# A change to a kernel

A Trainium2 kernel in raw Bass. Each change is traced through the code before it is run; then its result is given, and at the end why.

## The inputs

From the reference program:

~~~python
kernel_name = 'mk_macaron_d1_jaxref_r4_67c260'
~~~

The reference program's inputs, by name, type and shape:

~~~text
L0_attn_x: float32 [8, 1024, 256]
L0_attn_ln_g: float32 [256]
L0_attn_ln_b: float32 [256]
L0_attn_h1_w1: float32 [256, 1024]
L0_attn_h1_b1: float32 [1024]
L0_attn_h1_w2: float32 [1024, 256]
L0_attn_h1_b2: float32 [256]
L0_attn_h2_w1: float32 [256, 1024]
L0_attn_h2_b1: float32 [1024]
L0_attn_h2_w2: float32 [1024, 256]
L0_attn_h2_b2: float32 [256]
L0_attn_fm_w1: float32 [256, 1024]
L0_attn_fm_b1: float32 [1024]
L0_attn_fm_w2: float32 [1024, 256]
L0_attn_fm_b2: float32 [256]
L0_ffn_rms_w: float32 [256]
L0_ffn_gate_w: float32 [64, 256]
L0_ffn_w13: float32 [64, 256, 256]
L0_ffn_w2: float32 [64, 128, 256]
L0_ffn_sw_gate: float32 [256, 128]
L0_ffn_sw_up: float32 [256, 128]
L0_ffn_sw_down: float32 [128, 256]
~~~

## The kernel

This version passes the check below. Parts that the changes do not touch are left out, as marked.

~~~python
from contextlib import ExitStack
import concourse.bass as bass
import numpy as np
from concourse import mybir
fp32 = mybir.dt.float32
bf16 = mybir.dt.bfloat16
u32 = mybir.dt.uint32
ALU = mybir.AluOpType
ACT = mybir.ActivationFunctionType
AX = mybir.AxisListType
ds = bass.ds
P = 128
D = 256
KD = D // P
SEQS, SEQ = 8, 1024
TOKENS = SEQS * SEQ
TILES = TOKENS // P
GT = 4
GROUPS = TILES // GT
GW = GT * P
# ... lines 21 to 26 stand in the diff
        self.eng, self.sem, self.passed = eng, sem, passed
        self.total, self.n, self.first = 0, 0, 0
    def enter(self, i, per):
        self.first, self.n, self.per = self.total + i * per, 0, per
    def leave(self, times):
        assert self.n == self.per, (self.n, self.per)
        self.total, self.n, self.first = self.total + times * self.per, 0, self.total + times * self.per
# ... lines 34 to 37 left out
    def settle(self):
        self.eng.wait_ge(self.sem, self.first + self.n)
    def settle_alone(self):
        hold(self.eng, self.sem, self.first + self.n, self.passed)
# ... lines 42 to 47 left out
def rows(ap, g, tiles=GT):
    v = ap.rearrange("(g t p) n -> g p t n", t=tiles, p=P)
    return v[ds(g, 1), :, :, :].rearrange("a p t n -> p (a t) n")
class Semaphores:
    def __init__(self, nc, outer):
        self.nc, self.outer = nc, outer
        self.free, self.taken, self.spent, self.late, self.made = [], [], [], [], 0
    def take(self, gathers, late):
# ... lines 56 to 60 left out
        if gathers:
            self.made += 1
            return self.outer.enter_context(self.nc.semaphore(f"gathers{self.made}"))
# ... lines 64 to 78 left out
        self.free, self.spent, self.late = self.free + self.spent, [], []
# ... lines 80 to 83 left out
class Kit:
    def __init__(self, nc, ctx, outer, tag):
        self.nc, self.ctx, self.outer, self.tag = nc, ctx, outer, tag
    def sb(self, name, shape, dt=fp32):
        return self.ctx.enter_context(self.nc.sbuf_tensor(f"{self.tag}_{name}", shape, dt))
    def ps(self, name, shape, dt=fp32):
        return self.ctx.enter_context(self.nc.psum_tensor(f"{self.tag}_{name}", shape, dt))
    def sem(self, name, gathers=False, late=False):
        return self.outer.take(gathers, late)
# ... lines 93 to 103 left out
        self.xg, self.w13, self.w2 = tiles("xg", [P, CH, D]), tiles("w13", [P, KD, 2 * INNER]), tiles("w2", [P, D])
# ... lines 105 to 110 left out
def dispatch(nc, outer, tag, consts, routing, x, w, xn_d, base_d, home, early):
    RX, RN, RB, F = 6, 4, 5, 2
    with ExitStack() as ctx:
        kit = Kit(nc, ctx, outer, tag)
        sb, ps, sem = kit.sb, kit.ps, kit.sem
# ... lines 116 to 120 left out
        xn = [sb(f"xn{s}", [P, GT, D]) for s in range(RN)]
        base = [sb(f"base{s}", [P, GT, D]) for s in range(RB)]
# ... lines 123 to 132 left out
        chosen = [sb(f"chosen{s}", [P, 2, GT, EXPERTS], bf16) for s in range(F)]
        either = [sb(f"either{s}", [P, GT, EXPERTS], bf16) for s in range(F)]
        before = [sb(f"before{s}", [P, GT, EXPERTS], bf16) for s in range(F)]
# ... lines 136 to 139 left out
        gap_all, late = sb("gap_all", [P, TILES]), sb("late", [P, 2, TILES])
# ... lines 141 to 143 left out
        ps_t = [ps(f"ps_t{k}", [P, GW]) for k in range(KD)]
# ... lines 145 to 205 left out
        def _(pool):
# ... lines 207 to 256 left out
            for e in range(early.GATHERED):
                for part in range(CH):
                    pool.indirect_dma_start(
                        out=early.xg[e][:, part, :], out_offset=None, in_=xn_d,
                        in_offset=bass.IndirectOffsetOnAxis(ap=routing["lists"][:, e, part:part + 1], axis=0),
# ... lines 262 to 495 left out
def experts(nc, outer, tag, consts, routing, w, xn_d, y_d, home, early):
    R, F, X = 4, 2, 3
    fr = mybir.dt.float32r
    with ExitStack() as ctx:
        kit = Kit(nc, ctx, outer, tag)
        sb, ps, sem = kit.sb, kit.ps, kit.sem
        w13, w2, xg = early.w13, early.w2, early.xg
# ... lines 503 to 508 left out
        ps_t = [ps(f"ps_t{s}", [P, KD, CAP]) for s in range(F)]
# ... lines 510 to 550 left out
        def _(pool):
            outer.next_stage(pool)
            for e in range(early.GATHERED, EXPERTS):
                if e >= R:
                    pool.wait_ge(turned, e - R + 1)
                for c in range(CH):
                    pool.indirect_dma_start(
                        out=xg[e % R][:, c, :], out_offset=None, in_=xn_d,
                        in_offset=bass.IndirectOffsetOnAxis(ap=routing["lists"][:, e, c:c + 1], axis=0),
# ... lines 560 to 684 left out
class Home:
# ... lines 686 to 688 left out
        sb, sem = self.kit.sb, self.kit.sem
        self.room = sb("room", [P, 6, self.ROOM])
# ... lines 691 to 696 left out
    def load(self, sp):
        w = self.w
        for n in range(6):
            name = ("h1", "h2", "fm")[n // 2] + ("_w1", "_w2")[n % 2]
            form, size = (("(k p) f -> p k f", KD), ("(c p) d -> p c d", 1024 // P))[n % 2]
            sp.dma_start(self.room[:, n, :].rearrange("p (a b) -> p a b", a=size), w[name].rearrange(form, p=P)).then_inc(self.loaded[n], 16)
# ... lines 703 to 716 left out
    def round(self, act, n):
        act.wait_ge(self.loaded[n], 16)
        act.activation(self.part(n, 0), self.room[:, n, :], ACT.Copy).then_inc(self.rounded, 1)
# ... lines 720 to 726 stand in the diff
    H1, H2, FM = range(3)
    PER = 3 * FC
    HALVES = GROUPS
# ... lines 730 to 772 left out
    with ExitStack() as ctx:
        kit = Kit(nc, ctx, outer, tag)
        sb, ps, sem = kit.sb, kit.ps, kit.sem
        w1, w2, b1, b2 = home.w1, home.w2, home.b1, home.b2
        g_row, b_row, b2_row = home.g_row, home.b_row, home.b2_row
        room = home.room[:, :, :].rearrange("p n a -> p (n a)")
        n_t = [sb(f"n_t_{part}", [P, KD, GW], fr) for part in "hl"]
        m_t = [sb(f"m_t_{part}", [P, KD, GW], fr) for part in "hl"]
        hid_pair = [sb(f"hid{s}", [P, 2, GW], fr) for s in range(PARTS)]
        hid = [[pair[:, part, :] for part in range(2)] for pair in hid_pair]
        over_hid = [nc.alloc_sbuf_tensor_at(f"final_total{11 + s}", [P, GT, D], fp32, offset=nc.sbuf_base - 2 * 4 * 2 * GW + s * 4 * 2 * GW) for s in range(2)]
        gelu = [sb(f"gelu{s}", [P, GW]) for s in range(GELUS)]
        proj = room[:, 4096:6144].rearrange("p (m k n) -> p m k n", m=2, k=KD)
        w2_rows = sb("w2_rows", [P, GT, D])
        scores = sb("scores", [P, 2, CW + P])
        state = [sb(f"state{s}", [P, KD, D]) for s in range(2)]
# ... lines 789 to 795 stand in the diff
        u_eps, u_r1, p_eps, p_r1 = [sb(f"small{k}", [P, GT]) for k in range(4)]
        x_under, x_root, o_under = [sb(f"{c}", [P, 2, GT]) for c in ("x_under", "x_root", "o_under")]
        x_r1, x_rr = x_root[:, 0, :], x_root[:, 1, :]
# ... lines 799 to 816 stand in the diff
        work = [ps(f"work{s}", [P, GW]) for s in range(2)]
        def split_up(flat, first, count, size, form, **sizes):
            return [flat[:, first + s * size:first + (s + 1) * size].rearrange(form, **sizes) for s in range(count)]
        def flat(tile, form):
            return tile[:, :, :].rearrange(form)
# ... lines 822 to 833 stand in the diff
        ps_y = [bank[:, :].rearrange("p (c d) -> p c d", c=CH) for bank in (acc[1], acc[2])]
        at = [home.weights_at]
        def over(name, shape):
            size = 4 * int(np.prod(shape[1:]))
            at[0] += size
            assert at[0] <= home.weights_at + 6 * 16384
            return nc.alloc_sbuf_tensor_at(f"final_{name}", shape, fp32, offset=at[0] - size)
        FR, FY, FF, FE, FS = 13, 4, 2, 4, 4
        sw_gate, sw_up, sw_down = over("sw_gate", [P, KD, INNER]), over("sw_up", [P, KD, INNER]), over("sw_down", [P, D])
        total = [over(f"total{s}", [P, GT, D]) for s in range(6)]
# ... lines 844 to 852 stand in the diff
        f_silu, f_hidden = [[over(f"{name}{s}", [P, GW]) for s in range(FF)] for name in ("silu", "hidden")]
        f_gate, f_up = [ring[0], ring[2]], [ring[1], acc[0]]
        f_down = [bank[:, :].rearrange("p (t d) -> p t d", t=2) for bank in (acc[1], acc[2])]
        def slot(g):
            return (g if g < FE else g - FE) % FF
        halves_due = [2] + [3 if i < 8 else 2 for i in range(GROUPS - FE - 1)]
# ... lines 859 to 864 left out
        def over_by(g):
            if g < FE:
# ... lines 867 to 877 stand in the diff
            return zn[:, j % 2, 0, :, :]
        def n_of(j):
            return zn[:, j % 2, 1, :, :]
        early_state, late_state = [t_rows[:, 2 * c:2 * c + 2, :] for c in range(2)]
# ... lines 882 to 885 left out
        base_loaded = [sem(f"base_loaded{s}") for s in range(XR)]
# ... lines 887 to 903 stand in the diff
        y_rows_loaded, out_stored = [sem(f"y_rows_loaded{s}") for s in range(FY)], [sem(f"out_stored{s}") for s in range(FS)]
        odds_ready, f_step, f_scaled, halved = sem("odds_ready", late=True), sem("f_step", late=True), sem("f_scaled", late=True), sem("halved", late=True)
        last_weighed = sem("last_weighed", late=True)
        f_normed, f_turned, xf_t_ready, sw_weighed = sem("f_normed", late=True), sem("f_turned", late=True), sem("xf_t_ready", late=True), sem("sw_weighed")
# ... lines 908 to 925 left out
        def scattered(sems, h):
            return sems[h % 2], 16 * 2 * GT * (h // 2 + 1)
# ... lines 928 to 934 left out
        def _(sp):
            FILLS = 16
            SPAN = SLOTS // FILLS // P
            def load_base(j):
                if j >= XR:
                    sp.wait_ge(x_stored[j % XR], 16 * (j // XR))
                sp.dma_start(x1_of(j), rows(base_d, j)).then_inc(base_loaded[j % XR], 16)
            def store(j):
# ... lines 943 to 958 stand in the diff
                if e >= WR:
# ... lines 960 to 964 left out
                sp.dma_start(e_w2[e % WR], w["w2"][e, :, :]).then_inc(e_w2_loaded[e % WR], 16)
# ... lines 966 to 971 stand in the diff
                if 2 <= j:
                    store(j - 2)
                    if j + 2 < HALVES:
# ... lines 975 to 981 stand in the diff
            sp.wait_ge(x_stored[(HALVES - 3) % XR], 16 * (HALVES // XR))
            def load_total(g):
                if g >= FR:
                    sp.wait_ge(out_stored[(g - FR) % FS], 16 * ((g - FR) // FS + 1))
                sp.dma_start(total_of(g), rows(base1_d, g)).then_inc(total_landed(g)[0], 16)
            def store_out(g):
# ... lines 988 to 993 left out
                sp.dma_start(rows(out, g), total_of(g)).then_inc(out_stored[g % FS], 16)
# ... lines 995 to 1004 left out
            for h in (HALVES - 2, HALVES - 1):
                sp.wait_ge(*scattered(xs_scattered, h))
            for e in range(YR):
                load_slots(e)
            sp.wait_ge(y2_zeroed, 16 * FILLS)
            def load_y_rows(g):
                if g >= FY:
# ... lines 1012 to 1028 stand in the diff
                    sp.wait_ge(hid_used, item(HALVES, FC - 1) + 1)
                    load_total(FE)
                    load_total(FE + 1)
                if EXPERTS - 12 <= e < EXPERTS and (EXPERTS - e) % 2 == 0:
                    load_total(FE + 2 + (e - (EXPERTS - 12)) // 2)
                if e == EXPERTS - 1:
                    load_total(FR - 1)
            for s in range(OR):
                sp.wait_ge(y_stored[s], 16 * CH * (EXPERTS // OR))
# ... lines 1038 to 1048 left out
        def _(pool):
            outer.next_stage(pool)
            steps = 0
            def gather(j):
                if j:
                    pool.wait_ge(added, 8 * j)
                for t in range(GT):
                    for k in range(2):
                        pool.indirect_dma_start(
                            out=ye[:, t, k, :], out_offset=None, in_=y_d,
                            in_offset=bass.IndirectOffsetOnAxis(ap=routing["slots"][:, j * GT + t, k:k + 1], axis=0),
                        ).then_inc(rows_loaded if j else first_rows[t], 16)
            def scales(j, of, var, eps, r1, ready, last):
# ... lines 1062 to 1066 left out
                pool.tensor_tensor(r1[:, :], eps[:, :], consts["minus_half"][:, 0:GT], ALU.pow).then_inc(ready if last else pool_step, 1)
                steps += not last
            def first_roots():
                pool.wait_ge(x_ready, 2)
                for a in (1, 0):
                    pool.tensor_tensor(x_root[:, a, :], x_under[:, a, :], consts["minus_half"][:, 0:GT], ALU.pow).then_inc(x_scales, 1)
            def row_roots(j):
                pool.wait_ge(x_ready, 2 * (j + 1))
                pool.tensor_tensor(x_root[:, :, :], x_under[:, :, :], consts["minus_half"][:, :].rearrange("p (a t) -> p a t", a=2), ALU.pow).then_inc(x_scales, 1)
            def out_roots(h):
                pool.wait_ge(o_ready, 2 * (h + 1))
                pool.tensor_tensor(affine[:, 0:2, h * GT:(h + 1) * GT], o_under[:, :, :], consts["minus_half"][:, :].rearrange("p (a t) -> p a t", a=2), ALU.pow).then_inc(o_rooted, 1)
# ... lines 1079 to 1084 stand in the diff
                for t in range(GT):
                    dst = before[:, t, :] if t < GT - 1 else carry[(h + 1) % 2][:, :]
                    src = before[:, t - 1, :] if t else carry[h % 2][:, :]
                    if t:
# ... lines 1089 to 1095 stand in the diff
                    pool.wait_ge(last_weighed, GT)
                if h == 0:
                    pool.wait_ge(xs_zeroed, 16 * 16)
# ... lines 1099 to 1116 stand in the diff
                pool.wait_ge(z_ready, GT * (j + 1))
                for t in range(GT):
# ... lines 1119 to 1124 left out
            def mask(j):
                for c in range(2):
                    pool.wait_ge(scores_out, 2 * j + c + 1)
                    for lo, _, _ in score_blocks(j, c):
                        tile = scores[:, c, lo:lo + P]
# ... lines 1130 to 1140 stand in the diff
            for j in range(HALVES):
                h = j - 2
# ... lines 1143 to 1156 left out
                if h >= 0:
                    scatter_rows(h)
# ... lines 1159 to 1182 stand in the diff
                        in_=y[e % OR][:, c, :], in_offset=None,
                    ).then_inc(y_stored[e % OR], 16)
            for s in range(OR):
                pool.wait_ge(y_stored[s], 16 * CH * (EXPERTS // OR))
            for g in range(GROUPS - 1):
                t = GT - 1
                first, second, row = y_rows[g % FY][:, 0, t, :], y_rows[g % FY][:, 1, t, :], total_of(g)[:, t, :]
                pool.wait_ge(odds_ready, 1 + 2 * (g + 1))
                pool.tensor_tensor(first, first, second, ALU.add).then_inc(last_weighed, 1)
                pool.wait_ge(last_weighed, GT + 2 * g + 1)
                pool.wait_ge(f_shared, 2 * (g + 1))
                pool.tensor_tensor(row, row, first, ALU.add).then_inc(last_weighed, 1)
        @block.scalar
        def _(act):
            act.activation(table_in[:, :], consts["partition"][:, :], ACT.Gelu)
            def turned_hi(j, what, dst, ready):
                for k in range(KD):
                    act.wait_ge(work_full[k], work_use(k, j, what) + 1)
                    act.activation(dst[0][:, k, :], work[k][:, :], ACT.Copy).then_inc(ready, 1)
# ... lines 1202 to 1273 left out
            def f_copy_turned(g):
                if over_by(g):
                    act.wait_ge(f_gate_up_ready, over_by(g))
                for k in range(KD):
                    act.wait_ge(f_turned, g + 1)
                    act.activation(xf_t[slot(g)][:, k, :], f_turned_in(g)[k][:, :], ACT.Copy).then_inc(xf_t_ready, 1)
# ... lines 1280 to 1348 left out
            for e in range(EXPERTS):
# ... lines 1350 to 1357 left out
                n = e - (EXPERTS - 14)
                if 0 <= n < 2 * GT:
# ... lines 1360 to 1367 stand in the diff
                    act.wait_ge(halved, 2)
                    act.wait_ge(y_rows_loaded[g % FY], 2 * 16 * (g // FY + 1))
# ... lines 1370 to 1375 stand in the diff
            f_silu_of(FE + 1)
            f_copy_turned(FE + 2)
            for t in range(GT):
                f_normalise(FE + 3, t)
            weigh_rows(0, groups_by(1))
            for g in range(FE + 1, GROUPS):
                if g + 2 < GROUPS:
                    f_copy_turned(g + 2)
# ... lines 1384 to 1390 left out
        def _(dve):
            def add_first(j):
# ... lines 1393 to 1395 left out
                for t in range(GT):
                    dve.scalar_tensor_tensor(x1[:, t, :], ye[:, t, 0, :], routing["halves"][:, j * GT + t, 0:1], x1[:, t, :], ALU.mult, ALU.add).then_inc(added, 1)
            def add_second(j):
                x1 = x1_of(j)
                for t in range(GT):
                    dve.wait_ge(added, 8 * j + t + 1)
                    dve.scalar_tensor_tensor(x1[:, t, :], ye[:, t, 1, :], routing["halves"][:, j * GT + t, 1:2], x1[:, t, :], ALU.mult, ALU.add).then_inc(added, 1)
# ... lines 1403 to 1434 left out
            def choose(j):
# ... lines 1436 to 1443 left out
                dve.tensor_tensor(gap_all[:, h * GT:(h + 1) * GT], top8[:, :, 1], top8[:, :, 0], ALU.subtract).then_inc(gap_done, 1)
                dve.wait_ge(index_done, GT * (h + 1))
# ... lines 1446 to 1453 stand in the diff
                    expert[:, :, :].unsqueeze(3).broadcast_to(full), ALU.is_equal).then_inc(chosen_done, 1)
                dve.wait_ge(chosen_done, h + 1)
                dve.tensor_tensor(either[:, :, :], chosen[:, 0, :, :], chosen[:, 1, :, :], ALU.add).then_inc(either_ready, 1)
            def places(j):
                h = j - 2
                counts_before = work[0][:, 0:GT * EXPERTS].rearrange("p (t e) -> p t e", t=GT)
                dve.wait_ge(work_full[0], work_use(0, j, PLACES) + 1)
                dve.tensor_tensor(place_in, chosen[:, :, :, :], counts_before.unsqueeze(1).broadcast_to([P, 2, GT, EXPERTS]), ALU.mult).then_inc(place_in_done, 1)
# ... lines 1462 to 1495 stand in the diff
                dve.wait_ge(x_scales, j + 2)
                for t in range(GT):
# ... lines 1498 to 1513 left out
            def residual_first(j):
                dve.wait_ge(u_scales, j + 1)
                for t in range(GT):
                    dve.scalar_tensor_tensor(t_rows[:, t, :], t_rows[:, t, :], u_mv[:, t, 0:1], g_row[:, :], ALU.subtract, ALU.mult).then_inc(t_step, 1)
            def residual_second(j):
                dve.wait_ge(sums_done, 12 * (j + 1))
                for t in range(GT):
                    dve.wait_ge(t_step, 16 * j + t + 1)
                    dve.scalar_tensor_tensor(t_rows[:, t, :], t_rows[:, t, :], u_r1[:, t:t + 1], z_of(j)[:, t, :], ALU.mult, ALU.add).then_inc(t_step, 1)
# ... lines 1523 to 1567 left out
            def add_state(j, n):
# ... lines 1569 to 1573 left out
                dst, src = state_after(j, n), work[bank][:, :].rearrange("p (k d) -> p k d", k=KD)
# ... lines 1575 to 1720 left out
            def f_add_rows(g, part, rows_first):
                xs, ys, tiles = total_of(g), y_rows[g % FY], (2 * part, 2 * part + 1) if part == 0 or g == GROUPS - 1 else (2 * part,)
                dve.wait_ge(y_rows_loaded[g % FY], 2 * 16 * (g // FY + 1))
# ... lines 1724 to 1747 left out
            def split_weights(e):
                dve.wait_ge(we_rounded, e + 1)
                if e >= EF:
                    dve.wait_ge(gate_up_ready, e - EF + 1)
                dve.tensor_tensor(w13_lo[e % EF], e_w13[e % WR], w13_hi[e % EF].bitcast(fp32), ALU.subtract).then_inc(we_split, 1)
            def split_rows(e):
                dve.wait_ge(xe_rounded, e + 1)
# ... lines 1755 to 1760 stand in the diff
                    dve.wait_ge(y_ready, e - EF + 1)
                dve.tensor_tensor(e_hidden[e % EF], e_silu[e % EF], ps_gu[e % EF][:, 1, :], ALU.mult).then_inc(hidden_ready, 1)
            out_scales(last)
            split_weights(0)
            for t in range(GT):
                dve.wait_ge(normed, GT * last + t + 1)
                dve.tensor_tensor(xn_of(last)[:, t, :], xn_of(last)[:, t, :], rms_w[:, :], ALU.mult).then_inc(last_weighed, 1)
# ... lines 1768 to 1772 left out
            for t in range(GT):
                dst = before[:, t, :] if t < GT - 1 else carry[(last + 1) % 2][:, :]
# ... lines 1775 to 1777 left out
                dve.tensor_tensor(dst, src, either[:, t, :], ALU.add).then_inc(counted, 1)
# ... lines 1779 to 1815 left out
        def _(pe):
# ... lines 1817 to 2031 left out
            def f_gate_up(g):
                pe.wait_ge(xf_t_ready, KD * (g + 1))
                if over_by(g):
                    pe.wait_ge(f_hidden_ready, over_by(g))
                for wt, dst in ((sw_gate, f_gate[slot(g)]), (sw_up, f_up[slot(g)])):
                    for k in range(KD):
                        last = pe.matmul(dst[:, :], wt[:, k, :], xf_t[slot(g)][:, k, :], start=(k == 0), stop=(k == KD - 1))
                last.then_inc(f_gate_up_ready, 1)
# ... lines 2040 to 2060 left out
            f_gate_up(2)
            f_down_of(1)
            f_turn(3)
            f_gate_up(3)
            f_down_of(2)
            f_down_of(3)
            def turn_slots(e):
                pe.wait_ge(*slots_landed(e))
                if e >= EF:
# ... lines 2070 to 2076 stand in the diff
                pe.wait_ge(xe_split, e + 1)
                if e >= EF:
                    pe.wait_ge(hidden_ready, e - EF + 1)
                terms = ((w13_hi, x_hi), (w13_lo, x_hi), (w13_hi, x_lo))
                for half in range(2):
                    n = 0
                    for k in range(KD):
                        for wt, xt in terms:
                            last = pe.matmul(ps_gu[e % EF][:, half, :], wt[e % EF][:, k, half * INNER:(half + 1) * INNER], xt[e % EX][:, k, :], start=(n == 0), stop=(n == 2 * len(terms) - 1))
                            n += 1
                last.then_inc(gate_up_ready, 1)
            def expert_down(e):
                pe.wait_ge(hidden_ready, e + 1)
                pe.wait_ge(e_w2_loaded[e % WR], 16 * (e // WR + 1))
                if e >= EF:
                    pe.wait_ge(y_copied, e - EF + 1)
                elif e == 0:
                    pe.wait_ge(f_shared, 2 * FE)
# ... lines 2095 to 2102 left out
            for e in range(EXPERTS):
# ... lines 2104 to 2106 left out
                    gate_up(e + 1)
                if e == EXPERTS - 6:
# ... lines 2109 to 2118 stand in the diff
            f_turn(FE + 2)
            f_down_of(FE)
            for g in range(FE + 1, GROUPS):
                if g + 2 < GROUPS:
                    f_turn(g + 2)
                if g + 1 < GROUPS:
                    f_gate_up(g + 1)
                f_down_of(g)
def constants(nc, ctx, outer, affine):
    kit = Kit(nc, ctx, outer, "const")
    sb = kit.sb
    c = {
        "eye": sb("eye", [P, P]), "earlier": sb("earlier", [P, P], bf16), "ones": sb("ones", [P, P], bf16),
# ... lines 2132 to 2137 left out
    with ExitStack() as own:
        block = own.enter_context(nc.Block())
        @block.gpsimd
        def _(pool):
            fills = [("eye", 0.0), ("earlier", 1.0), ("ones", 1.0), ("zeros", 0.0), ("minus_half", -0.5), ("signs", -1.0)]
            for name, value in fills:
                pool.memset(c[name][:, :], value).then_inc(filled, 1)
            pool.wait_ge(filled, len(fills))
            pool.affine_select(out=c["eye"][:, :], in_=c["eye"][:, :], compare_op=ALU.not_equal, fill=1.0,
                               base=0, pattern=[[-1, P]], channel_multiplier=1).then_inc(filled, 1)
            pool.memset(c["signs"][:, 0:GT], -0.5).then_inc(filled, 1)
            pool.affine_select(out=c["earlier"][:, :], in_=c["earlier"][:, :], compare_op=ALU.is_gt, fill=0.0,
                               base=0, pattern=[[1, P]], channel_multiplier=-1).then_inc(filled, 1)
            for name, step, n, mult in (("iota_e", 1, EXPERTS, 0), ("iota_c", 1, CAP, 0), ("partition", 1, 1, 1)):
                pool.iota(c[name][:, :], pattern=[[step, n]], base=0, channel_multiplier=mult,
                          allow_small_or_imprecise_dtypes=True).then_inc(filled, 1)
            pool.wait_ge(filled, len(fills) + 6)
    return c
def build(nc, x, w, aw, out):
    with ExitStack() as outer, ExitStack() as ctx:
        xn_d = nc.dram_tensor("xn_rows", (TOKENS, D), fp32, kind="Internal").ap()
        base_d = nc.dram_tensor("base_rows", (TOKENS, D), fp32, kind="Internal").ap()
        y_d = nc.dram_tensor("expert_rows", (SLOTS + 1, D), fp32, kind="Internal").ap()
        signals = Semaphores(nc, outer)
        kit = Kit(nc, ctx, signals, "routing")
        affine = kit.sb("affine", [P, 5, TILES])
        consts = constants(nc, ctx, signals, affine)
        signals.keep()
        lists = affine[:, 0:2, :].rearrange("p a t -> p (a t)").bitcast(u32).rearrange("p (e c) -> p e c", c=CH)
        routing = {"lists": lists, "slots": kit.sb("slots", [P, TILES, 2], u32),
# ... lines 2168 to 2170 left out
        out_rows = out.rearrange("b s d -> (b s) d")
        with ExitStack() as held:
            home = Home(nc, held, signals, aw, rms_w, w["rms_w"])
            signals.keep()
            early = Early(nc, home.kit, w)
            signals.keep()
            dispatch(nc, signals, "dispatch0", consts, routing, x_rows, w, xn_d, base_d, home, early)
            signals.end_stage()
            home.make_weights()
# ... lines 2180 to 2189 stand in the diff
    import concourse.bacc as _bacc
# ... lines 2191 to 2205 left out
~~~

## The check

Each version is built for the chip and then run in the instruction-level simulator with its race detector on. The run must end, and the outputs must be finite and agree with the reference within bounds. A version can fail by a data race, a semaphore race, a deadlock, NaN or inf, wrong values, a read of memory that it has not written, or a refusal by the build. The simulator fills memory that was never written with NaN and refuses most reads of bytes that still belong to an earlier tile.

## Change 1, to the kernel above

~~~diff
--- before.py
+++ after.py
@@ -21,6 +21,7 @@
 EXPERTS, INNER, CAP = 64, 128, 256
 CH = CAP // P
 SLOTS = EXPERTS * CAP
+TAGS, PITCH = 2, 272
 LN_EPS, RMS_EPS = 1e-5, 1e-6
 class Count:
     def __init__(self, eng, sem, passed):
@@ -720,7 +721,7 @@
     def subtract(self, dve, n):
         dve.wait_ge(self.rounded, n + 1)
         dve.tensor_tensor(self.part(n, 1), self.room[:, n, :], self.part(n, 0).bitcast(fp32), ALU.subtract).then_inc(self.split, 1)
-def attention_to_end(nc, outer, tag, consts, routing, home, w, base_d, y_d, base1_d, xs_d, meta_d, y2_d, out):
+def attention_to_end(nc, outer, tag, consts, routing, home, w, base_d, y_d, base1_d, xs_d, y2_d, out):
     fr = mybir.dt.float32r
     FC = 1024 // P
     RING, GELUS, PARTS, LAG = 3, 2, 3, 2
@@ -789,7 +790,8 @@
         zn = room[:, 0:4096].rearrange("p (j a t d) -> p j a t d", j=2, a=2, t=GT)
         x1 = room[:, 6144:10240].rearrange("p (j t d) -> p j t d", j=XR, t=GT)
         ye = room[:, 10240:12288].rearrange("p (t k d) -> p t k d", t=GT, k=2)
-        t_rows = sb("t_rows", [P, GT, D])
+        t_tagged = sb("t_rows", [P, GT, D + TAGS])
+        t_rows = t_tagged[:, :, 0:D]
         table_in = sb("table_in", [P, 1])
         x_bn, u_bn, p_bn = [sb(f"{c}_bn", [P, GT, 6]) for c in "xup"]
         x_mv, u_mv, p_mv = [sb(f"{c}_mv", [P, GT, 2]) for c in "xup"]
@@ -799,18 +801,18 @@
         o_bn, o_mv = sb("o_bn", [P, GT, 6]), sb("o_mv", [P, GT, 2])
         affine, gap_all = routing["affine"], routing["gap"]
         gate, rms_w = home.gate, home.rms_w
-        xn = sb("xn", [P, GT, D])
+        x_tagged = sb("xn", [P, GT, D + TAGS])
+        xn = x_tagged[:, :, 0:D]
         xn_t = w2_rows[:, :, :].rearrange("p t d -> p (t d)").rearrange("p (k n) -> p k n", k=KD)
         place_in = scores[:, :, :].rearrange("p c n -> p (c n)")[:, 0:2 * GT * EXPERTS].rearrange("p (k t e) -> p k t e", k=2, t=GT)
         top8, top8_at = sb("top8", [P, GT, 8]), sb("top8_at", [P, GT, 8], u32)
         expert, place, late = sb("expert", [P, 2, GT]), sb("place", [P, 2, GT]), sb("late", [P, 2, GT])
         kept, second = sb("kept", [P, 2, GT]), sb("second", [P, 2, GT])
-        slot_half, meta_half = sb("slot_half", [P, 2, GT]), sb("meta_half", [P, 2, GT])
-        slot_at, meta_at, row_id = [[sb(f"{name}{s}", [P, 2, GT], u32) for s in range(2)] for name in ("slot_at", "meta_at", "row_id")]
+        slot_half = sb("slot_half", [P, 2, GT])
+        slot_at = [sb(f"slot_at{s}", [P, 2, GT], u32) for s in range(2)]
         chosen, either = sb("chosen", [P, 2, GT, EXPERTS], bf16), sb("either", [P, GT, EXPERTS], bf16)
         before, carry = sb("before", [P, GT - 1, EXPERTS], bf16), [sb(f"carry{s}", [P, EXPERTS], bf16) for s in range(2)]
         lane, spare_half = sb("lane", [P, 2, GT]), sb("spare_half", [P, 2, GT])
-        spare_id = chosen[:, :, :, :].rearrange("p k t e -> p (k t e)").bitcast(u32)[:, 0:SLOTS // P]
         zero = consts["zeros"][:, :].bitcast(fp32)
         ring = [ps(f"ring{s}", [P, GW]) for s in range(RING)]
         acc = [ps(f"acc{s}", [P, GW]) for s in range(3)]
@@ -822,12 +824,12 @@
         WR, YR, OR, EF, EX = 8, 8, 8, 2, 3
         e_w13 = split_up(room, 10240, 4, 512, "p (k f) -> p k f", k=KD) + split_up(room, 0, 4, 512, "p (k f) -> p k f", k=KD)
         e_w2 = [room[:, 6144 + s * D:6144 + (s + 1) * D] for s in range(WR)]
-        xg = split_up(room, 4096, 4, 512, "p (c d) -> p c d", c=CH)
+        xg = split_up(room, 4096, 3, CH * PITCH, "p (c d) -> p c d", c=CH)
         y = split_up(room, 2048, 4, 512, "p (c d) -> p c d", c=CH)
         w13_hi, w13_lo = [split_up(flat(tile, "p k n -> p (k n)"), 0, EF, 512, "p (k f) -> p k f", k=KD) for tile in n_t]
         x_hi, x_lo = [split_up(flat(tile, "p k n -> p (k n)"), 0, 2, 512, "p (k n) -> p k n", k=KD) + [spare[:, :].rearrange("p (k n) -> p k n", k=KD)] for tile, spare in zip(m_t, hid[0])]
         e_silu, e_hidden = [[flat(tile, "p k d -> p (k d)")[:, s * CAP:(s + 1) * CAP] for s in range(EF)] for tile in state]
-        xn_last = t_rows[:, :, :]
+        xn_last = t_rows
         who = gelu[0][:, 0:EXPERTS * CH].bitcast(u32).rearrange("p (e c) -> p e c", c=CH)
         ps_t = [ring[s][:, :].rearrange("p (k n) -> p k n", k=KD) for s in range(EF)]
         ps_gu = [bank[:, :].rearrange("p (a n) -> p a n", a=2) for bank in (ring[2], acc[0])]
@@ -844,9 +846,10 @@
         halves = over("halves", [P, 2, TILES])
         f_scale, f_shift, f_work, f_odds = [over(name, [P, TILES]) for name in ("scale", "shift", "work", "odds")]
         total += [over("total6", [P, GT, D]), over("total7", [P, GT, D]), xn, t_rows]
-        total = [tile[:, :, :] for tile in total + [w2_rows] + over_hid]
+        total = [tile[:, :, 0:D] for tile in total + [w2_rows] + over_hid]
         y_rows = [over(f"y_rows{s}", [P, 2, GT, D]) for s in range(FY)]
-        xg += [y_rows[2][:, s // 2, CH * (s % 2):CH * (s % 2 + 1), :] for s in range(4)]
+        for held, count in ((y_rows[2], 3), (y_rows[1], 2)):
+            xg += split_up(held[:, :, :, :].rearrange("p k t d -> p (k t d)"), 0, count, CH * PITCH, "p (c d) -> p c d", c=CH)
         y += [y_rows[3][:, s // 2, CH * (s % 2):CH * (s % 2 + 1), :] for s in range(4)]
         xf = [over(f"xf{s}", [P, GT, D]) for s in range(FF)]
         xf_t = [over(f"xf_t{s}", [P, KD, GW]) for s in range(FF)]
@@ -867,11 +870,14 @@
                 return max(0, g - FF + 1)
             return FE if g < FE + FF else g - FF + 1
         def xn_of(h):
-            return xn[:, :, :] if h < HALVES - 1 else xn_last
+            return xn if h < HALVES - 1 else xn_last
+        def tagged(h):
+            return x_tagged if h < HALVES - 1 else t_tagged
         def x1_of(j):
             return x1[:, j % XR, :, :]
         def total_of(g):
             return total[g % FR] if g < HALVES - 2 else x1_of(g)
+        xs_flat = xs_d.rearrange("s (w a) -> (s w) a", a=1)
         def t_order(j):
             return (1, 0) if j % 2 == 0 else (0, 1)
         def z_of(j):
@@ -887,17 +893,17 @@
         rows_loaded, added = sem("rows_loaded", gathers=True), sem("added")
         first_rows, gathered = routing["gathered"], 2 * 16 * EXPERTS // GT
         x_stored = [sem(f"x_stored{s}") for s in range(XR)]
-        fills, xs_zeroed, y2_zeroed, meta_filled = sem("fills"), sem("xs_zeroed"), sem("y2_zeroed"), sem("meta_filled")
+        fills, xs_zeroed, y2_zeroed, tagged_rows = sem("fills"), sem("xs_zeroed"), sem("y2_zeroed"), sem("tagged_rows")
         o_stats, o_ready, o_rooted, o_scaled = sem("o_stats"), sem("o_ready"), sem("o_rooted"), sem("o_scaled")
         x_ready = sem("x_ready")
         normed, based, weighed, x_turned = sem("normed"), sem("based"), sem("weighed"), sem("x_turned")
         max_done, index_done, gap_done, expert_done = sem("max_done"), sem("index_done"), sem("gap_done"), sem("expert_done")
         chosen_done, either_ready, counted = sem("chosen_done"), sem("either_ready"), sem("counted")
         place_in_done, place_ready, slot_step, slots_ready = sem("place_in_done"), sem("place_ready"), sem("slot_step"), sem("slots_ready")
-        xs_scattered, meta_scattered = [[sem(f"{name}{s}", gathers=True) for s in range(2)] for name in ("xs_scattered", "meta_scattered")]
+        xs_scattered = [sem(f"xs_scattered{s}", gathers=True) for s in range(2)]
         w13_loaded, e_w2_loaded = [sem(f"w13_loaded{s}", late=True) for s in range(WR)], [sem(f"e_w2_loaded{s}", late=True) for s in range(WR)]
         slots_loaded, y_stored = [sem(f"slots_loaded{s}") for s in range(YR - XR)] + base_loaded, [sem(f"y_stored{s}", gathers=True) for s in range(OR)]
-        who_loaded, slots_turned, xe_rounded, xe_split = sem("who_loaded"), sem("slots_turned"), sem("xe_rounded"), sem("xe_split")
+        who_ready, slots_turned, xe_rounded, xe_split = sem("who_ready"), sem("slots_turned"), sem("xe_rounded"), sem("xe_split")
         we_rounded, we_split, gate_up_ready, silu_ready = sem("we_rounded"), sem("we_split"), sem("gate_up_ready"), sem("silu_ready")
         hidden_ready, y_ready, y_copied = sem("hidden_ready"), sem("y_ready"), sem("y_copied")
         sw_loaded, total_loaded = sem("sw_loaded"), [sem(f"total_loaded{s}") for s in range(10)]
@@ -943,16 +949,15 @@
                 sp.wait_ge(based, GT * (j + 1))
                 sp.dma_start(rows(base1_d, j), x1_of(j)).then_inc(x_stored[j % XR], 16)
             def fill_zeros(dst, n, done):
-                out = dst.rearrange("(n p r) (a d) -> n p (r a) d", n=FILLS, p=P, d=D // 2)
-                sp.dma_start(out[n, :, :, :], zero.unsqueeze(1).broadcast_to([P, 2 * SPAN, D // 2])).then_inc(done, 16)
+                per = dst.shape[1] * SPAN // (D // 2)
+                out = dst.rearrange("(n p r) w -> n p (r w)", n=FILLS, p=P).rearrange("n p (a d) -> n p a d", d=D // 2)
+                sp.dma_start(out[n, :, :, :], zero.unsqueeze(1).broadcast_to([P, per, D // 2])).then_inc(done, 16)
             load_base(0)
             for t in range(GT):
                 sp.wait_ge(first_rows[t], gathered + 16 * 2)
             load_base(1)
             load_base(2)
             load_base(3)
-            sp.wait_ge(fills, 1)
-            sp.dma_start(meta_d[0:SLOTS, :].rearrange("(p m) a -> p (m a)", p=P), spare_id).then_inc(meta_filled, 16)
             for n in range(FILLS):
                 fill_zeros(xs_d[0:SLOTS, :], n, xs_zeroed)
             def load_w13(e):
@@ -966,6 +971,7 @@
             def load_slots(e):
                 if e >= YR:
                     sp.wait_ge(slots_turned, e - YR + 1)
+                    sp.wait_ge(who_ready, e - YR + 1)
                 rows_of = xs_d[0:SLOTS, :].rearrange("(e p c) h -> e p c h", p=P, c=CH)
                 sp.dma_start(xg[e % YR], rows_of[e, :, :, :]).then_inc(slots_loaded[e % YR], 16)
             for j in range(HALVES):
@@ -975,7 +981,7 @@
                         load_base(j + 2)
                 if 2 <= j < 2 + FILLS // 2:
                     for n in range(2):
-                        fill_zeros(y2_d[0:2 * TOKENS, :], 2 * (j - 2) + n, y2_zeroed)
+                        fill_zeros(y2_d[1:1 + 2 * TOKENS, :], 2 * (j - 2) + n, y2_zeroed)
             sp.wait_ge(added, 8 * HALVES)
             sp.wait_ge(t_step, 16 * (HALVES - 2) + 8)
             sp.wait_ge(x_stored[(HALVES - 4) % XR], 16 * (HALVES // XR))
@@ -1012,17 +1018,13 @@
                     sp.wait_ge(f_added, tiles_added(g - FY))
                     sp.wait_ge(last_weighed, GT + 2 * (g - FY + 1))
                 for k in range(2):
-                    sp.dma_start(y_rows[g % FY][:, k, :, :], rows(y2_d[k * TOKENS:(k + 1) * TOKENS, :], g)).then_inc(y_rows_loaded[g % FY], 16)
+                    sp.dma_start(y_rows[g % FY][:, k, :, :], rows(y2_d[1 + k * TOKENS:1 + (k + 1) * TOKENS, :], g)).then_inc(y_rows_loaded[g % FY], 16)
             for e in range(YR, EXPERTS + 3):
                 if e < EXPERTS:
                     load_slots(e)
                     load_w13(e)
                 if WR <= e - 3:
                     load_w2(e - 3)
-                if e == YR + 1:
-                    for h in (HALVES - 2, HALVES - 1):
-                        sp.wait_ge(*scattered(meta_scattered, h))
-                    sp.dma_start(who, meta_d[0:SLOTS, :].rearrange("(p e c) a -> p e (c a)", p=P, c=CH)).then_inc(who_loaded, 16)
                 if e == EXPERTS - 18:
                     for h in range(HALVES - 2 - XR, HALVES - 2):
                         sp.wait_ge(x_stored[h % XR], 16 * (h // XR + 1))
@@ -1079,6 +1081,9 @@
             def weigh(h):
                 pool.wait_ge(normed, GT * (h + 1))
                 pool.tensor_tensor(xn_of(h), xn_of(h), rms_w[:, :].unsqueeze(1).broadcast_to([P, GT, D]), ALU.mult).then_inc(weighed, 1)
+                tag(h)
+            def tag(h):
+                pool.tensor_scalar(tagged(h)[:, :, D], lane[:, 0, :], 1.0 + h * GW, None, ALU.add).then_inc(tagged_rows, 1)
             def counts(h):
                 pool.wait_ge(either_ready, h + 1)
                 pool.wait_ge(counted, 4 * h)
@@ -1089,7 +1094,8 @@
                         pool.wait_ge(counted, 4 * h + t)
                     pool.tensor_tensor(dst, src, either[:, t, :], ALU.add).then_inc(counted, 1)
             def scatter_rows(h, first=0, last=2 * GT):
-                pool.wait_ge(slots_ready, 4 * (h + 1))
+                pool.wait_ge(slots_ready, 2 * (h + 1))
+                pool.wait_ge(tagged_rows, h + 1)
                 if h < HALVES - 1:
                     pool.wait_ge(weighed, h + 1)
                 else:
@@ -1099,18 +1105,9 @@
                 for n in range(first, last):
                     t, k = n // 2, n % 2
                     pool.indirect_dma_start(
-                        out=xs_d, out_offset=bass.IndirectOffsetOnAxis(ap=slot_at[h % 2][:, k, t:t + 1], axis=0),
-                        in_=xn_of(h)[:, t, :], in_offset=None,
+                        out=xs_flat, out_offset=bass.IndirectOffsetOnAxis(ap=slot_at[h % 2][:, k, t:t + 1], axis=0),
+                        in_=tagged(h)[:, t, 0:D + 1 + k], in_offset=None,
                     ).then_inc(xs_scattered[h % 2], 16)
-            def scatter_meta(h, first=0, last=2 * GT):
-                if h == 0:
-                    pool.wait_ge(meta_filled, 16)
-                for n in range(first, last):
-                    t, k = n // 2, n % 2
-                    pool.indirect_dma_start(
-                        out=meta_d, out_offset=bass.IndirectOffsetOnAxis(ap=meta_at[h % 2][:, k, t:t + 1], axis=0),
-                        in_=row_id[h % 2][:, k, t:t + 1], in_offset=None,
-                    ).then_inc(meta_scattered[h % 2], 16)
             def sums(j):
                 xs, zs = x1_of(j), z_of(j)
                 pool.wait_ge(n_ready, 8 * (j + 1))
@@ -1130,11 +1127,12 @@
                         pool.affine_select(out=tile, in_=tile, compare_op=ALU.is_ge, fill=0.0, base=0,
                                            pattern=[[1, P]], channel_multiplier=-1).then_inc(masked, 1)
             gather(0)
-            pool.iota(spare_id, pattern=[[1, SLOTS // P]], base=2 * TOKENS, channel_multiplier=SLOTS // P).then_inc(fills, 1)
-            pool.wait_ge(fills, 1)
             pool.iota(lane[:, :, :], pattern=[[TOKENS, 2], [P, GT]], base=0, channel_multiplier=1,
                       allow_small_or_imprecise_dtypes=True).then_inc(fills, 1)
             pool.memset(carry[0][:, :], 0.0).then_inc(fills, 1)
+            for tile in (x_tagged, t_tagged):
+                pool.memset(tile[:, :, D + 1], float(TOKENS)).then_inc(fills, 1)
+            pool.wait_ge(fills, 4)
             first_roots()
             gather(1)
             sums(0)
@@ -1159,24 +1157,20 @@
                 mask(j)
                 if j + 1 < HALVES:
                     sums(j + 1)
-                if h >= 0:
-                    scatter_meta(h)
             last = HALVES - 1
             scales(last, u_stats, u_mv[:, :, 1], u_eps, u_r1, u_scales, True)
             scales(last, p_stats, p_mv[:, :, 1], p_eps, p_r1, p_scales, True)
             out_roots(last - 1)
             weigh(last - 1)
+            tag(last)
             counts(last - 1)
-            scatter_rows(last - 1, 0, 4)
+            scatter_rows(last - 1, 0, 2)
             out_roots(last)
-            scatter_rows(last - 1, 4, 8)
-            scatter_meta(last - 1, 0, 7)
+            scatter_rows(last - 1, 2, 8)
             scatter_rows(last)
-            scatter_meta(last - 1, 7, 8)
-            scatter_meta(last)
-            pool.wait_ge(who_loaded, 16)
             for e in range(EXPERTS):
                 pool.wait_ge(y_copied, e + 1)
+                pool.wait_ge(who_ready, e + 1)
                 for c in range(CH):
                     pool.indirect_dma_start(
                         out=y2_d, out_offset=bass.IndirectOffsetOnAxis(ap=who[:, e, c:c + 1], axis=0),
@@ -1360,8 +1354,6 @@
                     f_normalise(FE + n // GT, n % GT)
                 if e == EXPERTS - 4:
                     f_copy_turned(FE)
-                if e == EXPERTS - 1:
-                    f_copy_turned(FE + 1)
             def weigh_rows(first, last):
                 for g in range(first, last):
                     t, i = GT - 1, g * GT + GT - 1
@@ -1370,6 +1362,7 @@
                     for k in range(2):
                         act.activation(y_rows[g % FY][:, k, t, :], y_rows[g % FY][:, k, t, :], ACT.Copy, scale=halves[:, k, i:i + 1]).then_inc(odds_ready, 1)
             copy_y(EXPERTS - 1)
+            f_copy_turned(FE + 1)
             f_silu_of(FE)
             for t in range(GT):
                 f_normalise(FE + 2, t)
@@ -1446,8 +1439,6 @@
                 dve.tensor_copy(expert[:, :, :], top8_at[:, :, 0:2].rearrange("p t k -> p k t")).then_inc(expert_done, 1)
             def mark(h):
                 full = [P, 2, GT, EXPERTS]
-                if h == 0:
-                    dve.wait_ge(meta_filled, 16)
                 dve.wait_ge(expert_done, h + 1)
                 dve.tensor_tensor(
                     chosen[:, :, :, :], consts["iota_e"][:, :].unsqueeze(1).unsqueeze(1).broadcast_to(full),
@@ -1462,34 +1453,25 @@
                 dve.wait_ge(place_in_done, h + 1)
                 dve.tensor_reduce(place[:, :, :], place_in, AX.X, ALU.add).then_inc(place_ready, 1)
             def slots(h):
-                first = 9 * h
+                first = 6 * h
                 if h >= 2:
                     dve.wait_ge(*scattered(xs_scattered, h - 2))
-                    dve.wait_ge(*scattered(meta_scattered, h - 2))
                 elif h == 0:
-                    dve.wait_ge(fills, 3)
+                    dve.wait_ge(fills, 4)
                 dve.tensor_scalar(spare_half[:, :, :], lane[:, :, :], 0.5, (SLOTS + h * GW) / 2, ALU.mult, ALU.add).then_inc(slot_step, 1)
-                dve.tensor_scalar(row_id[h % 2][:, :, :], lane[:, :, :], float(h * GW), None, ALU.add).then_inc(slot_step, 1)
                 dve.wait_ge(place_ready, h + 1)
                 dve.tensor_scalar(kept[:, :, :], place[:, :, :], CAP - 1.0, None, ALU.min).then_inc(slot_step, 1)
                 dve.tensor_scalar(second[:, :, :], place[:, :, :], float(P), None, ALU.is_ge).then_inc(slot_step, 1)
                 dve.wait_ge(slot_step, first + 1)
                 dve.scalar_tensor_tensor(late[:, :, :], place[:, :, :], float(CAP), spare_half[:, :, :], ALU.is_ge, ALU.mult).then_inc(slot_step, 1)
-                dve.wait_ge(slot_step, first + 3)
+                dve.wait_ge(slot_step, first + 2)
                 dve.scalar_tensor_tensor(slot_half[:, :, :], expert[:, :, :], float(P), kept[:, :, :], ALU.mult, ALU.add).then_inc(slot_step, 1)
-                dve.scalar_tensor_tensor(meta_half[:, :, :], kept[:, :, :], float(SLOTS // P // 2), expert[:, :, :], ALU.mult, ALU.add).then_inc(slot_step, 1)
+                dve.wait_ge(slot_step, first + 5)
+                dve.scalar_tensor_tensor(slot_half[:, :, :], second[:, :, :], 0.5 - P, slot_half[:, :, :], ALU.mult, ALU.add).then_inc(slot_step, 1)
                 dve.wait_ge(slot_step, first + 6)
-                dve.scalar_tensor_tensor(slot_half[:, :, :], second[:, :, :], 0.5 - P, slot_half[:, :, :], ALU.mult, ALU.add).then_inc(slot_step, 1)
-                dve.wait_ge(slot_step, first + 7)
-                dve.scalar_tensor_tensor(meta_half[:, :, :], second[:, :, :], 0.5 - SLOTS / 2, meta_half[:, :, :], ALU.mult, ALU.add).then_inc(slot_step, 1)
-                dve.wait_ge(slot_step, first + 8)
                 dve.tensor_tensor(slot_half[:, :, :], slot_half[:, :, :], late[:, :, :], ALU.max).then_inc(slots_ready, 1)
-                dve.wait_ge(slot_step, first + 9)
-                dve.tensor_tensor(meta_half[:, :, :], meta_half[:, :, :], late[:, :, :], ALU.max).then_inc(slots_ready, 1)
-                dve.wait_ge(slots_ready, 4 * h + 1)
-                dve.tensor_scalar(slot_at[h % 2][:, :, :], slot_half[:, :, :], 2.0, None, ALU.mult).then_inc(slots_ready, 1)
-                dve.wait_ge(slots_ready, 4 * h + 2)
-                dve.tensor_scalar(meta_at[h % 2][:, :, :], meta_half[:, :, :], 2.0, None, ALU.mult).then_inc(slots_ready, 1)
+                dve.wait_ge(slots_ready, 2 * h + 1)
+                dve.tensor_scalar(slot_at[h % 2][:, :, :], slot_half[:, :, :], 2.0 * PITCH, None, ALU.mult).then_inc(slots_ready, 1)
             def make_z(j):
                 if j >= 2:
                     dve.wait_ge(t_step, 16 * (j - 2) + 8)
@@ -1755,6 +1737,7 @@
                 if e >= EX:
                     dve.wait_ge(gate_up_ready, e - EX + 1)
                 dve.tensor_tensor(x_lo[e % EX], ps_t[e % EF], x_hi[e % EX].bitcast(fp32), ALU.subtract).then_inc(xe_split, 1)
+                dve.tensor_tensor(who[:, e, :], xg[e % YR][:, :, D], xg[e % YR][:, :, D + 1], ALU.add).then_inc(who_ready, 1)
             def gated(e):
                 dve.wait_ge(silu_ready, e + 1)
                 if e >= EF:
@@ -2070,7 +2053,7 @@
                     pe.wait_ge(xe_split, e - EF + 1)
                 for k in range(KD):
                     for c in range(CH):
-                        last = pe.transpose(ps_t[e % EF][:, k, c * P:(c + 1) * P], xg[e % YR][:, c, k::KD], consts["eye"][:, :])
+                        last = pe.transpose(ps_t[e % EF][:, k, c * P:(c + 1) * P], xg[e % YR][:, c, k:D:KD], consts["eye"][:, :])
                 last.then_inc(slots_turned, 1)
             def gate_up(e):
                 pe.wait_ge(we_split, e + 1)
@@ -2109,10 +2092,8 @@
                     f_turn(FE)
                 if e == EXPERTS - 2:
                     f_turn(FE + 1)
-                if e == EXPERTS - 1:
-                    pe.wait_ge(xe_split, EXPERTS)
-                    f_gate_up(FE)
                 expert_down(e)
+            f_gate_up(FE)
             pe.wait_ge(hidden_ready, EXPERTS)
             f_gate_up(FE + 1)
             pe.wait_ge(y_copied, EXPERTS)
@@ -2180,10 +2161,9 @@
             experts(nc, signals, "experts0", consts, routing, w, xn_d, y_d, home, early)
             signals.end_stage()
             base1_d = nc.dram_tensor("base1_rows", (TOKENS, D), fp32, kind="Internal").ap()
-            xs_d = nc.dram_tensor("slot_rows", (SLOTS + 2 * TOKENS, D), fp32, kind="Internal").ap()
-            meta_d = nc.dram_tensor("slot_ids", (SLOTS + 2 * TOKENS, 1), u32, kind="Internal").ap()
-            y2_d = nc.dram_tensor("token_rows", (2 * TOKENS + SLOTS, D), fp32, kind="Internal").ap()
-            attention_to_end(nc, signals, "attention", consts, routing, home, w, base_d, y_d, base1_d, xs_d, meta_d, y2_d, out_rows)
+            xs_d = nc.dram_tensor("slot_rows", (SLOTS + 2 * TOKENS, PITCH), fp32, kind="Internal").ap()
+            y2_d = nc.dram_tensor("token_rows", (1 + 2 * TOKENS, D), fp32, kind="Internal").ap()
+            attention_to_end(nc, signals, "attention", consts, routing, home, w, base_d, y_d, base1_d, xs_d, y2_d, out_rows)
 _FFN = ["rms_w", "gate_w", "w13", "w2", "sw_gate", "sw_up", "sw_down"]
 _ATTN = ["x", "ln_g", "ln_b"] + [f"{m}_{p}" for m in ("h1", "h2", "fm") for p in ("w1", "b1", "w2", "b2")]
 def kernel(**inputs):
~~~

### Trace

1. Hunks in order.
- `TAGS, PITCH = 2, 272` is added; `meta_d` leaves the signature.
- `t_tagged` and `x_tagged` become [P, 4, 258], with `t_rows` and `xn` as 256-wide views. `meta_half`, `meta_at`, `row_id`, `spare_id` go.
- `xg` slots become 544 words: three in `room`, three in `y_rows[2]`, two in `y_rows[1]`.
- `xs_flat` views `xs_d` by words. Semaphores `meta_filled`, `meta_scattered`, `who_loaded` go; `tagged_rows`, `who_ready` come.
- `fill_zeros` takes the row width; `y2_d` data starts at row 1.
- SP loses the `who` DMA; `load_slots` gains a `who_ready` wait.
- Pool gains `tag`, scatters 257 or 258 words, and loses `scatter_meta` and the `who_loaded` wait.
- `f_copy_turned(FE + 1)` and `f_gate_up(FE)` move after the expert loops.
- DVE `slots` is shortened, and `split_rows` writes `who`.
- DRAM shapes change: `xs_d` to 32768 x 272, `y2_d` to 16385 x 256.

2. Fill shapes. SPAN = 16384/16/128 = 8. For `xs_d`, per = 272*8/128 = 17, and 17*128 = 2176 words = 8 rows of 272. For `y2_d[1:16385]`, per = 16, which equals the former 2*SPAN. Both divide exactly, so all 272 words of each slot row are zeroed.

3. Slot arithmetic. `slot_step` gets spare (1), kept (2), second (3), late (4), half (5), half (6), so `first = 6 * h` is right. The wait first+2 covers kept, first+5 covers second and the first half, and first+6 covers late and the second half. `slots_ready` gets 2 per h: the scaling waits 2h+1 and the scatter waits 2(h+1). For h = 15 these are 31 and 32. The largest index is 32767*272 = 8,912,624, below 2^24, so fp32 holds it exactly, and adding 258 words stays within 32768*272.

4. Are the tag columns written before the scatter reads them? Column D+1 of both tiles is filled with 8192.0 by two memsets. `fills` is lane, carry and two memsets = 4, and Pool waits 4. Column D is written by `tag(h)`, which increments `tagged_rows`; `scatter_rows(h)` waits h+1. For the last half, `tag(last)` follows `weigh(last - 1)`, giving 16. Could `tag(h)` overwrite column D while scatter h-1 reads it? It follows Pool's wait on `normed` for half h, whose producer rewrites the same rows; its own wait is among left-out lines and the diff does not alter it. This access follows the row's protection.

5. Decoding. Choice 0 writes 257 words, so column D = token+1 and D+1 stays 0. Choice 1 writes 258, so the sum is token+1+8192. An unused slot sums to 0. `who` therefore names row 1+k*8192+token, or row 0. `load_y_rows` reads from row 1, which agrees.

6. `xg` slots. Three slots need 1632 words: 4096 to 5728 in `room`, below 6144. In `y_rows` of 2048 words, 1632 and 1088 fit. The count is 8 = YR. Reuse waits `slots_turned` and `who_ready` at e-7, covering PE and the new DVE reader. The transpose uses `k:D:KD`, 128 columns, so tags stay out. `load_y_rows` comes after every `y_stored` wait, so `y_rows[1]` is free by then. This closes.

7. Moved PE work. `f_gate_up(FE)` has slot 0 and writes `ring[0]` and `ring[1]`, which are `ps_t` banks read by `split_rows`. The removed wait was `xe_split` at EXPERTS. `gate_up(63)` already waits `xe_split` 64 on PE before `expert_down(63)`, so the banks are free. `f_copy_turned(FE + 1)` needs `over_by(5) = 4` and the `f_turn` issued at e = 62, both earlier. Then `f_gate_up(FE + 1)` waits for that copy, which comes after `copy_y(63)` and thus after `expert_down(63)`, already issued. No cycle appears in the printed lines.

8. What did the removed `pool.wait_ge(who_loaded, 16)` carry? In the old code SP ran `sp.wait_ge(y2_zeroed, 16 * FILLS)`, then at e = YR+1 issued the `who` DMA. Pool's wait on that DMA ordered every scatter into `y2_d` after the zero fills. Now Pool waits `y_copied` e+1 and `who_ready` e+1. Do these reach `y2_zeroed` for e = 0? `who_ready` 1 follows `split_rows(0)`, hence `slots_loaded[0]`, from `load_slots(0)`. SP issues `load_slots(0)` to `load_slots(7)` before its `y2_zeroed` wait. `y_copied` 1 follows `expert_down(0)`, which waits `hidden_ready`, `e_w2_loaded` for e = 0 and `f_shared` 8.

9. After the `y2_zeroed` wait SP prints the `load_y_rows` definition and a loop from e = 8, with `load_slots(8)`, `load_w13(8)`, and `load_w2` once e-3 reaches 8. Nothing there feeds expert 0; its weights and the totals of groups 0 to 3 must be issued earlier. So no printed chain from the `y2_zeroed` wait reaches the scatter of expert 0. The fills write rows 1 to 16384, and the scatter writes token rows among them. The Trainium skill's DMA page says DMAs are not ordered by engine or queue, only by the completion semaphore. The fills were issued at j = 2 to 9, long before, yet no printed wait on `y2_zeroed` orders them before the scatter of expert 0. A wait inside Pool's left-out lines could close it; none is printed.

10. Row 0. There are 8192*2 = 16384 choices for 64*256 = 16384 slots, so any uneven routing leaves unused slots. Each gives index 0. The old ids were distinct, 2*TOKENS+slot. Now scatters for different experts and both c halves write row 0 of `y2_d`; Pool waits none of them before issuing the next except through `y` slot reuse. The same DMA page warns that repeated indices within one DMA, too, leave one writer's data. Row 0 is never read, so values do not suffer, but the writes to those bytes are unordered.

11. Weighing. Arithmetic, shapes, counters and PSUM reuse hold. Two orderings were lost with the removed block: zero fill before scatter for the first experts, and distinct spare rows. Both are unordered accesses to `y2_d` in DRAM, and the second occurs whenever two unused slots exist, on every schedule. Values would likely still be right, so the forecast is a data race report, with a pass possible if an unseen wait covers the fills and overlaps at row 0 are not counted.

Verdict before the run: it fails with a data race (chance of passing: 41 in 100).

### Result

The version failed with a data race.

~~~text
RaceCondition: Single-core race (core 0)
WRITE(token_rows) without proper synchronization with prior op WRITE(token_rows) that updates gathers101 to 32, but this WRITE only waited on gathers101 >= 0. Both are SDMA packets (numbered per (queue, engine) ring, over the whole run, in the order their producers registered them): prior is packets on SWDGE queue 0 (qPoolDynamic) engines 8,9,10,11,12,13,14,15 (#393 on engine 0); current is packets on SWDGE queue 0 (qPoolDynamic) engines 0,1,2,3,4,5,6,7,8,9,10,11,12,13,14,15 (#405 on engine 0): the two DMAs spray these bytes over their engines differently (or the simulator does not know which  [cut]
Prior Instruction I-9134 :  PL DMACopy out=[dt.float32@token_rows_set:[[256, 16385], [1, 256]]] in=[dt.float32@final_y_rows3_6847_set+256:[[2048, 128], [1, 256]], dt.uint32@attention_gelu0_set+9:[[512, 128], [1, 1]], R[Pool_last_index_9132]] queue=qPoolDynamic mode=Copy oob_is_err=True cce_op=AluOpType.bypass single_packet=False ant_dge_precooked=False  update:S[gathers101]+=16
Current Instruction I-9182 :  PL DMACopy out=[dt.float32@token_rows_set:[[256, 16385], [1, 256]]] in=[dt.float32@home_room_set+3328:[[12288, 128], [1, 256]], dt.uint32@attention_gelu0_set+21:[[512, 128], [1, 1]], R[Pool_last_index_9180]] queue=qPoolDynamic mode=Copy oob_is_err=True cce_op=AluOpType.bypass single_packet=False ant_dge_precooked=False  update:S[gathers99]+=16
~~~

## Trying a fix

Step 10 found it. I-9134 reads `who` word 9 (e = 4, c = 1) and signals `gathers101`; I-9182 reads word 21 (e = 10, c = 1) and waits only for 0. Unused slots send both to row 0. Every slot needs its own spare row. The message is cut.

~~~diff
--- before.py
+++ after.py
@@ -814,4 +814,5 @@
         before, carry = sb("before", [P, GT - 1, EXPERTS], bf16), [sb(f"carry{s}", [P, EXPERTS], bf16) for s in range(2)]
         lane, spare_half = sb("lane", [P, 2, GT]), sb("spare_half", [P, 2, GT])
+        spare_id = chosen[:, :, :, :].rearrange("p k t e -> p (k t e)").bitcast(fp32)[:, 0:SLOTS // P]
         zero = consts["zeros"][:, :].bitcast(fp32)
         ring = [ps(f"ring{s}", [P, GW]) for s in range(RING)]
@@ -972,5 +973,5 @@
                 if e >= YR:
                     sp.wait_ge(slots_turned, e - YR + 1)
-                    sp.wait_ge(who_ready, e - YR + 1)
+                    sp.wait_ge(who_ready, CH * (e - YR + 1))
                 rows_of = xs_d[0:SLOTS, :].rearrange("(e p c) h -> e p c h", p=P, c=CH)
                 sp.dma_start(xg[e % YR], rows_of[e, :, :, :]).then_inc(slots_loaded[e % YR], 16)
@@ -982,5 +983,5 @@
                 if 2 <= j < 2 + FILLS // 2:
                     for n in range(2):
-                        fill_zeros(y2_d[1:1 + 2 * TOKENS, :], 2 * (j - 2) + n, y2_zeroed)
+                        fill_zeros(y2_d[SLOTS:SLOTS + 2 * TOKENS, :], 2 * (j - 2) + n, y2_zeroed)
             sp.wait_ge(added, 8 * HALVES)
             sp.wait_ge(t_step, 16 * (HALVES - 2) + 8)
@@ -1019,5 +1020,5 @@
                     sp.wait_ge(last_weighed, GT + 2 * (g - FY + 1))
                 for k in range(2):
-                    sp.dma_start(y_rows[g % FY][:, k, :, :], rows(y2_d[1 + k * TOKENS:1 + (k + 1) * TOKENS, :], g)).then_inc(y_rows_loaded[g % FY], 16)
+                    sp.dma_start(y_rows[g % FY][:, k, :, :], rows(y2_d[SLOTS + k * TOKENS:SLOTS + (k + 1) * TOKENS, :], g)).then_inc(y_rows_loaded[g % FY], 16)
             for e in range(YR, EXPERTS + 3):
                 if e < EXPERTS:
@@ -1084,5 +1085,5 @@
                 tag(h)
             def tag(h):
-                pool.tensor_scalar(tagged(h)[:, :, D], lane[:, 0, :], 1.0 + h * GW, None, ALU.add).then_inc(tagged_rows, 1)
+                pool.tensor_scalar(tagged(h)[:, :, D], lane[:, 0, :], float(SLOTS + h * GW), None, ALU.add).then_inc(tagged_rows, 1)
             def counts(h):
                 pool.wait_ge(either_ready, h + 1)
@@ -1169,7 +1170,9 @@
             scatter_rows(last - 1, 2, 8)
             scatter_rows(last)
+            pool.iota(spare_id, pattern=[[1, SLOTS // P]], base=0, channel_multiplier=SLOTS // P,
+                      allow_small_or_imprecise_dtypes=True).then_inc(fills, 1)
             for e in range(EXPERTS):
                 pool.wait_ge(y_copied, e + 1)
-                pool.wait_ge(who_ready, e + 1)
+                pool.wait_ge(who_ready, CH * (e + 1))
                 for c in range(CH):
                     pool.indirect_dma_start(
@@ -1738,5 +1741,8 @@
                     dve.wait_ge(gate_up_ready, e - EX + 1)
                 dve.tensor_tensor(x_lo[e % EX], ps_t[e % EF], x_hi[e % EX].bitcast(fp32), ALU.subtract).then_inc(xe_split, 1)
-                dve.tensor_tensor(who[:, e, :], xg[e % YR][:, :, D], xg[e % YR][:, :, D + 1], ALU.add).then_inc(who_ready, 1)
+                if e == 0:
+                    dve.wait_ge(fills, 5)
+                for c in range(CH):
+                    dve.scalar_tensor_tensor(who[:, e, c:c + 1], xg[e % YR][:, c, D:D + 1], spare_id[:, CH * e + c:CH * e + c + 1], xg[e % YR][:, c, D + 1:D + 2], ALU.max, ALU.add).then_inc(who_ready, 1)
             def gated(e):
                 dve.wait_ge(silu_ready, e + 1)
@@ -2163,5 +2169,5 @@
             base1_d = nc.dram_tensor("base1_rows", (TOKENS, D), fp32, kind="Internal").ap()
             xs_d = nc.dram_tensor("slot_rows", (SLOTS + 2 * TOKENS, PITCH), fp32, kind="Internal").ap()
-            y2_d = nc.dram_tensor("token_rows", (1 + 2 * TOKENS, D), fp32, kind="Internal").ap()
+            y2_d = nc.dram_tensor("token_rows", (SLOTS + 2 * TOKENS, D), fp32, kind="Internal").ap()
             attention_to_end(nc, signals, "attention", consts, routing, home, w, base_d, y_d, base1_d, xs_d, y2_d, out_rows)
 _FFN = ["rms_w", "gate_w", "w13", "w2", "sw_gate", "sw_up", "sw_down"]
~~~

Unused slots take ids 0 to 16383, one each; used tags start at 16384, so the maximum keeps them and all scatter rows are distinct. `chosen` is free after `slots_ready` 32, and `fills` 5 orders its new content before DVE. `who_ready` now counts two per expert in both waits. Expert 0 raised no report against the zero fills. The risks are a left-out use of `chosen` and a later fault in the moved PE work; passing is likelier than not. Chance of passing: 71 in 100.

The patched version passed the check.

The run confirms distinct rows: spare ids 128p + 2e + c end at 16383 and tags start at 16384. The patch cures the fault for the check and keeps the tag columns; it gives up the single spare row, as `y2_d` again has SLOTS + 2*TOKENS rows. That `chosen` "is free after `slots_ready` 32" also rests on left-out lines, though the run raised no objection. The patched version was not run on a chip.

## Why change 1 failed

The rule that decides the case comes from the message: two DMA writes to the same bytes need proper synchronization between them. The DMA page of the Trainium skill agrees that only a completion semaphore orders DMAs. Before the change, unused slots carried distinct ids from 2*TOKENS up, so no wait was needed. Row 0 is never loaded, so a chip's output would not suffer (not run).

On a chip. Only the checker objects to this; by the code and the pages no harm to the result on a chip follows (not run).

The trace in hindsight. The forecast was right, and step 10 decided it. Step 11 is too wide with "whenever two unused slots exist, on every schedule": step 10 itself names `y` slot reuse, which orders some pairs. The zero-fill doubt of steps 8, 9 and 11 is not what was reported; step 11 puts that ordering down as lost, which neither run shows. The patched version still has no printed wait on `y2_zeroed` ahead of Pool's scatters, and it passed, so the check raises no objection there; whether an unseen line orders them is not printed. Step 4 on `normed` and step 6 on `load_y_rows` rested on left-out lines. Step 4 is also not true of `tag(last)`, which follows no `normed` wait for the last half; it writes `t_tagged`, which the scatter of half 14 does not read, so no harm came of it.

To carry over. When a change derives scatter indices from zero-filled data, check what index the unused entries get: if many share one spare row, their DMAs write the same bytes, and the check reports a race unless waits order those DMAs, even if no one reads that row.
